# A change to a kernel

A Trainium2 kernel in raw Bass. Each change is traced through the code before it is run; then its result is given, and at the end why.

## The inputs

The reference program's inputs, by name, type and shape:

~~~text
x: float32 [64, 128, 256]
adj: int32 [128, 128]
L0_gnn_W: float32 [256, 128]
L0_gnn_a: float32 [2, 128, 1]
L0_ffn_Wq: float32 [256, 512]
L0_ffn_Wgate: float32 [256, 4]
L0_ffn_Wk: float32 [256, 512]
L0_ffn_Wv: float32 [256, 512]
L0_ffn_Wb: float32 [256, 8]
L0_ffn_Wa: float32 [256, 8]
L0_ffn_A_log: float32 [8]
L0_ffn_dt_bias: float32 [8]
L0_ffn_Wg: float32 [256, 512]
L0_ffn_o_norm_weight: float32 [64]
L0_ffn_Wo: float32 [512, 256]
L1_gnn_Wq: float32 [256, 256]
L1_gnn_bq: float32 [256]
L1_gnn_Wk: float32 [256, 256]
L1_gnn_bk: float32 [256]
L1_gnn_Wv: float32 [256, 256]
L1_gnn_bv: float32 [256]
L1_gnn_Wo: float32 [256, 256]
L1_gnn_bo: float32 [256]
L1_ffn_expert_sel: float32 [32, 256]
L1_ffn_keys: float32 [32, 256, 128]
L1_ffn_values: float32 [32, 128, 256]
~~~

## The kernel

This version passes the check below. Parts that the changes do not touch are left out, as marked.

~~~python
from contextlib import ExitStack
import numpy as np
import concourse.bass as bass
from concourse import mybir
ALU = mybir.AluOpType
ACT = mybir.ActivationFunctionType
AX = mybir.AxisListType
F32 = mybir.dt.float32
BF16 = mybir.dt.bfloat16
I32 = mybir.dt.int32
U32 = mybir.dt.uint32
P = 128
D = 256
F1 = 128
H = 8
DK = 64
# ... lines 17 to 33 left out
OFFD = BK * NB_ * (NB_ - 1) // 2
# ... lines 35 to 40 left out
class Count:
    def __init__(self, ctx, nc, name, per, unit=1, again=False):
        self.sem = ctx.enter_context(nc.semaphore(name))
        self.per, self.unit, self.first = per, unit, int(again)
    def at(self, turn, k):
        assert k or self.first or (isinstance(turn, int) and turn)
        return turn * (self.per * self.unit) + (k * self.unit + self.first)
def start_at_one(engine, counts):
    for count in counts:
# ... lines 50 to 53 left out
        self.count, self.engine, self.turn, self.k = count, engine, turn, 0
# ... lines 55 to 62 left out
def hold(engine):
    engine.nop(nofuse=True)
def constants(nc, ctx, dram):
    def sb(name, shape, dt=F32):
        return ctx.enter_context(nc.sbuf_tensor(name, shape, dt))
# ... lines 68 to 70 left out
        "before": sb("before", [P, P], BF16),
        "ones_bf": sb("ones_bf", [P, P], BF16),
        "ones": sb("ones", [P, P]),
        "after": sb("after", [P, P]),
# ... lines 75 to 96 left out
    made = c["made"] = ctx.enter_context(nc.semaphore("const_made"))
    zeroed = ctx.enter_context(nc.semaphore("const_zeroed"))
    params = ctx.enter_context(nc.semaphore("params_loaded"))
    steps = ctx.enter_context(nc.semaphore("const_steps"))
    acted = ctx.enter_context(nc.semaphore("const_exp"))
    reached = ctx.enter_context(nc.semaphore("const_reached"))
    with nc.Block() as block:
        @block.sync
        def _(sp):
# ... lines 106 to 110 left out
        def _(pool):
# ... lines 112 to 137 left out
        def _(act):
# ... lines 139 to 141 left out
        def _(dve):
# ... lines 143 to 174 left out
def phase_rows(nc, c, dram, NB):
# ... lines 176 to 178 left out
    def sb(name, shape, dt=F32):
        return ctx.enter_context(nc.sbuf_tensor(name, shape, dt))
    def count(name, per, unit=1, again=False):
        counts.append(Count(ctx, nc, "a_" + name, per, unit, again))
        return counts[-1]
    with ctx:
# ... lines 185 to 191 left out
        mv = sb("a_mv", [P, U, 2])
        var = sb("a_var", [P, U])
        rstd = sb("a_rstd", [P, U])
        xn = sb("a_xn", [P, U, D])
# ... lines 196 to 268 left out
        w_in = ctx.enter_context(nc.semaphore("a_w_in"))
        att_ready = ctx.enter_context(nc.semaphore("a_att_ready"))
# ... lines 271 to 273 left out
        rstd_ready = count("rstd_ready", 2)
# ... lines 275 to 322 left out
        with nc.Block() as block:
            @block.sync
            def _(sp):
# ... lines 326 to 397 left out
            def _(pe):
# ... lines 399 to 408 left out
                with pe.Fori(0, TURNS) as it:
# ... lines 410 to 497 left out
                    for u in range(U):
# ... lines 499 to 507 left out
                        for t in range(2):
                            prods = ps[:, u, 0:HG].rearrange("p g (t k a i) -> p t g k a i", t=2, k=NB_, a=2)
                            for k in range(NB_):
                                rows = slice(P * t + BK * k, P * t + BK * k + BK)
                                for q in range(HQ):
                                    for g in range(HG):
                                        h = HQ * g + q
                                        part = slice(DK * (h % 2), DK * (h % 2) + DK)
# ... lines 516 to 519 left out
            def _(act):
                a = nc.scalar
                with act.Fori(0, TURNS) as it:
# ... lines 523 to 540 left out
                    for n, bank in enumerate((1, 2, 0, 1)):
                        for u in range(U):
                            act.wait_ge(proj_ps.sem, proj_ps.at(it, n * U + u + 1))
                            a.activation(tanh[:, u, n], ps[:, u, bank], ACT.Tanh, scale=0.5).then_inc(tanh_ready.sem, 1)
# ... lines 545 to 549 left out
                    for at, (n, u) in enumerate(PERMUTED):
# ... lines 551 to 562 left out
                        if n < 2:
                            dst = vs[:, u, n]
                        elif n == 6:
                            dst = krow[:, u]
                        else:
                            which, half = (0, n - 2) if n < 4 else (1, n - 4)
                            dst = kqT[:, u, which, 2 * half:2 * half + 2]
                        a.activation(dst, ps[:, u, n % 3], ACT.Copy).then_inc(perm_sb.sem, 1)
# ... lines 571 to 586 left out
            def _(pool):
                g = nc.gpsimd
                def deviations(it, n):
                    pool.wait_ge(var_ready.sem, var_ready.at(it, n + 1))
                    g.tensor_tensor(rstd[:], var[:], c["minus_half"][:, 0:U], ALU.pow).then_inc(rstd_ready.sem, 1)
# ... lines 592 to 625 left out
            def _(dve):
# ... lines 627 to 634 left out
                def layernorm(src, it, n):
# ... lines 636 to 642 left out
                    v.tensor_scalar(var[:], mv[:, :, 1], LN_EPS, None, ALU.add).then_inc(var_ready.sem, 1)
                    dve.wait_ge(rstd_ready.sem, rstd_ready.at(it, n + 1))
                    if n == 0:
                        dve.wait_ge(x1nT_ps.sem, x1nT_ps.at(it, 0))
                    for u in range(U):
                        v.tensor_scalar(xn[:, u], src[:, u], mv[:, u, 0:1], rstd[:, u:u + 1],
                                        ALU.subtract, ALU.mult).then_inc(xn_ready.sem, 1)
# ... lines 650 to 654 left out
                def turn(it, following):
                    chain = Chain(dve_step, dve, it)
                    def project(first, last):
                        for n in range(first, last):
                            for u in range(U):
                                dve.wait_ge(tanh_ready.sem, tanh_ready.at(it, n * U + u + 1))
                                dst = (qk[:, u, 0], qk[:, u, 1], vv[:, u], gg[:, u])[n]
                                v.scalar_tensor_tensor(dst, tanh[:, u, n], 1.0, ps[:, u, (1, 2, 0, 1)[n]], ALU.add,
                                                       ALU.mult).then_inc(proj_sb.sem, 1)
# ... lines 664 to 687 left out
                    v.tensor_tensor(ez[:, :, 0:E0], sm_proj[:, :, 0:E0], lmax[:].unsqueeze(2).to_broadcast([P, U, E0]),
                                    ALU.subtract)
# ... lines 690 to 726 left out
                    project(0, 2)
# ... lines 728 to 742 left out
                    project(2, 4)
# ... lines 744 to 751 left out
                    chain.done(v.tensor_tensor(onehot[:], from_e[:, :, :, 0:E0], from_e[:, :, :, 1:E0 + 1], ALU.subtract))
# ... lines 753 to 767 left out
                    for u in range(U):
                        dve.wait_ge(decay_ready.sem, decay_ready.at(it, u + 1))
                        for n, dst in enumerate((acomp, pcomp)):
                            last = v.tensor_tensor(dst[:, u].rearrange("p g t k i -> p (g t k) i"),
# ... lines 772 to 779 left out
        with nc.Block() as block:
            @block.gpsimd
            def _(pool):
                for semaphore in [w_in, att_ready] + [each.sem for each in counts]:
                    pool.sem_clear(semaphore)
def phase_mix(nc, c, dram, NB):
    ctx = ExitStack()
    counts = []
    def sb(name, shape, dt=F32):
        return ctx.enter_context(nc.sbuf_tensor(name, shape, dt))
    def count(name, per, unit=1, again=False):
        counts.append(Count(ctx, nc, "c_" + name, per, unit, again))
        return counts[-1]
# ... lines 793 to 798 left out
    with ctx:
# ... lines 800 to 841 left out
        ps = ctx.enter_context(nc.psum_tensor("c_ps", [P, 8, 512], F32))
        pulled = ps[:, 0:HG, 0:NB_ * DK].rearrange("p g (k d) -> p k g d", d=DK)
        solved = ps[:, 2:2 + HG, 0:NB_ * DK].rearrange("p g (k d) -> p k g d", d=DK)
        FILL = 4
        w_in = ctx.enter_context(nc.semaphore("c_w_in"))
# ... lines 847 to 885 left out
        betas_loaded = ctx.enter_context(nc.semaphore("b_betas_loaded"))
        betas_ps = ctx.enter_context(nc.semaphore("b_betas_ps"))
        betas_sb = ctx.enter_context(nc.semaphore("b_betas_sb"))
        x_made = ctx.enter_context(nc.semaphore("b_x_made"))
# ... lines 890 to 900 left out
        def multiply_on(waits, engine, steps, lo, hi, prod, at, s):
# ... lines 902 to 906 left out
            row = x_of[:, s:s + 1, lo:hi, 0:cols].to_broadcast([P, rows, hi - lo, cols])
            waits.wait_ge(steps.sem, steps.at(at, 2 * (s % SET)))
            engine.tensor_tensor(p, factor, row, ALU.mult).then_inc(steps.sem, 1)
        def subtract_on(waits, engine, steps, lo, hi, prod, at, s):
# ... lines 911 to 916 left out
            engine.tensor_tensor(below, below, p, ALU.subtract).then_inc(steps.sem, 1)
        def key_part(q):
            return slice(DK * (q % 2), DK * (q % 2) + DK)
# ... lines 920 to 923 left out
        def block_cols(k):
            return slice(HK * k, HK * k + HK)
        def head_cols(k, g):
            return slice(HK * k + DK * g, HK * k + DK * g + DK)
# ... lines 928 to 944 left out
        def part(place, ahead):
# ... lines 946 to 950 left out
        with nc.Block() as block:
            @block.sync
            def _(sp):
# ... lines 954 to 977 left out
                def load_systems(g):
                    sp.dma_start(a_in[:], dram["acomp"][bass.ds(g * GROUP, GROUP)].rearrange("b p t h i -> p b (t h) i")).then_inc(a_loaded.sem, 16)
                def store_inverse(g):
                    sp.dma_start(dram["inv"][bass.ds(g * GROUP, GROUP)].rearrange("b p t h i -> p b (t h i)"),
                                 inv_out[:].rearrange("p (b s) i -> p b (s i)", b=GROUP)).then_inc(inv_stored.sem, 16)
                def turn(it, before, following, place):
# ... lines 984 to 994 left out
                    if part(place, IN) == GROUP - 1 and works(place, IN + 1):
# ... lines 996 to 998 left out
                    if following is not None:
                        if part(place, 1) == 0:
# ... lines 1001 to 1020 left out
                    if part(place, OUT) == GROUP - 1 and works(place, OUT):
# ... lines 1022 to 1047 left out
            def _(pe):
                mm, tr = nc.tensor.matmul, nc.tensor.transpose
                def products(it, t):
                    pe.wait_ge(kq_in[t].sem, kq_in[t].at(it, 1))
                    hold(pe)
                    for k in range(NB_ - 1):
                        at, n = off_at(k, k + 1), P - BK * (k + 1)
                        for q in range(HQ):
                            for g in range(HG):
                                dst = ps[quad(held(q, g)), FILL + 2 + g, 0:2 * OFFD].rearrange("p (a s) -> p a s", a=2)
                                last = mm(dst[:, :, at:at + n], kqT[key_part(q), t, 0, pair_of(q, g), BK * k:BK * k + BK],
# ... lines 1059 to 1075 left out
                def solve(it, t, k, src):
                    for q in range(HQ):
                        for g in range(HG):
                            last = mm(solved[quad(held(q, g)), k, g], inv[quad(q), t, NB_ * g + k], src[quad(q), DK * g:DK * g + DK],
# ... lines 1080 to 1111 left out
                def project(it):
                    pe.wait_ge(yT_ready.sem, yT_ready.at(it, 1))
                    for k in range(4):
                        last = mm(ps[:, FILL, 0:D], yT[:, k], wo[:, k], start=k == 0, stop=k == 3)
                    last.then_inc(out_ps.sem, 1)
# ... lines 1117 to 1176 left out
                def turn(it, before, following, entering, leaving):
# ... lines 1178 to 1224 left out
                    if before is not None:
                        project(before)
# ... lines 1227 to 1239 left out
                def tail(it):
# ... lines 1241 to 1250 left out
                    project(it)
# ... lines 1252 to 1265 left out
            def _(act):
# ... lines 1267 to 1282 left out
                def stage_systems(it, place):
                    act.wait_ge(a_loaded.sem, a_loaded.at(group(place, IN), 1))
                    act.wait_ge(sys_ps.sem, sys_ps.at(it + (IN - 1), 1))
                    now = slice(SET * part(place, IN), SET * part(place, IN) + SET)
                    a.activation(a_now[:], a_in[:].rearrange("p b s i -> p i (b s)")[:, now], ACT.Copy).then_inc(a_ready.sem, 1)
                def keep_inverse(at, bank, now, stored_before):
# ... lines 1289 to 1291 left out
                    rows = slice(SET * now, SET * now + SET)
# ... lines 1293 to 1298 left out
                def turn(it, before, following, place):
                    take(it, 0, 0)
                    if before is not None:
                        out_sb(before, 1)
                    take(it, 0, 1)
                    if before is not None:
                        rows0(before)
                    take(it, 0, 2)
                    if works(place, IN):
                        stage_systems(it, place)
                    take(it, 0, 3)
                    if before is not None:
                        squares(before)
                    act.wait_ge(state_ps.sem, state_ps.at(it, 1))
                    a.activation(state[:].rearrange("p x g d -> p (x g) d"), ps[:, 0:4, 0:DK], ACT.Copy).then_inc(state_ready.sem, 1)
                    take(it, 1, 0)
                    take(it, 1, 1)
                    if works(place, OUT):
                        keep_inverse(it + OUT, FILL + 3, part(place, OUT), group(place, OUT) if part(place, OUT) == 0 else None)
                    if before is not None:
                        y_sb(before)
                    take(it, 1, 2)
                    out_sb(it, 0)
                    take(it, 1, 3)
# ... lines 1323 to 1330 left out
            def _(pool):
# ... lines 1332 to 1352 left out
                def hand_back(at, now, of):
# ... lines 1354 to 1357 left out
                    rows = slice(SET * now, SET * now + SET)
                    scale = betas[:, bass.ds(of, 1)].rearrange("p a (k r) -> p (a r) k", k=NB_)[:, rows]
                    g.tensor_tensor(x_now[:].rearrange("p r (k c) -> p r k c", c=BK), x_of[:, rows],
                                    scale.unsqueeze(3).to_broadcast([P, SET, NB_, BK]), ALU.mult).then_inc(x_ready.sem, 1)
# ... lines 1362 to 1381 left out
                def second_half(it, place):
                    now = part(place, SOLVED)
                    for s in range(2 if now else 0, SET):
                        step(it + SOLVED, SET * now + s)
                def first_half(it, place):
                    now = part(place, SOLVED + 1)
# ... lines 1388 to 1392 left out
                def turn(it, before, following, place):
                    pool.wait_ge(krow_in.sem, krow_in.at(it, 2))
                    if before is not None:
                        pool.wait_ge(state_ps.sem, state_ps.at(before, 1))
                    g.tensor_tensor(krow_edge[:].rearrange("p (k h d) -> p k h d", k=NB_, d=DK), krow[:].rearrange("p (k h d) -> p k h d", k=NB_, d=DK),
                                    edge[:, 0:NB_ * HG].rearrange("p (k h) -> p k h", k=NB_).unsqueeze(3).to_broadcast([P, NB_, HG, DK]),
                                    ALU.mult).then_inc(krow_ready.sem, 1)
                    if works(place, SOLVED):
                        second_half(it, place)
                    if following is not None:
                        pool.wait_ge(q_ready[1].sem, q_ready[1].at(it, 1))
                        decays(following)
                    if before is not None:
                        norms(before)
                    if works(place, SOLVED):
                        hand_back(it + SOLVED, part(place, SOLVED), group(place, SOLVED))
                    if works(place, SOLVED + 1):
                        first_half(it, place)
# ... lines 1411 to 1415 left out
            def _(dve):
# ... lines 1417 to 1427 left out
                def remainder(it, t, k):
                    dve.wait_ge(rest_ps.sem, rest_ps.at(it, t * (NB_ - 1) + k))
                    src = base1 if t else vs[:, 0]
                    v.tensor_tensor(by_head(rest[:]), by_head(src[:, block_cols(k)]), pulled[:, k], ALU.subtract).then_inc(rest_ready.sem, 1)
# ... lines 1432 to 1440 left out
                def normed(it):
# ... lines 1442 to 1461 left out
                def enter(at, bank, now, of):
                    dve.wait_ge(sys_ps.sem, sys_ps.at(at, 1))
                    if not isinstance(at, int) or at >= GROUP:
# ... lines 1465 to 1467 left out
                    v.tensor_tensor(a_sys[:, SET * now:SET * now + SET].rearrange("p i k c -> p i (k c)"), ps[:, bank].rearrange("p (n s) -> p n s", n=SET),
                                    betas[:, bass.ds(of, 1)].to_broadcast([P, SET, P]), ALU.mult).then_inc(sys_sb.sem, 1)
# ... lines 1470 to 1486 left out
                def turn(it, before, following, place):
                    at, now, solving = it + SOLVED, part(place, SOLVED), works(place, SOLVED)
                    later, then, starting = it + (SOLVED + 1), part(place, SOLVED + 1), works(place, SOLVED + 1) and part(place, SOLVED + 1)
# ... lines 1490 to 1518 left out
                    v.tensor_tensor(base1[:], vs[:, 1], from0[:], ALU.subtract).then_inc(base1_ready.sem, 1)
# ... lines 1520 to 1524 left out
                    if before is not None:
                        normed(before)
                    dve.wait_ge(base1_ready.sem, base1_ready.at(it, 1))
                    remainder(it, 1, 1)
                    if works(place, IN):
                        enter(it + IN, FILL + 2, part(place, IN), group(place, IN))
# ... lines 1531 to 1546 left out
                def tail(it):
                    rows1(it)
                    means(it)
                    normed(it)
# ... lines 1551 to 1556 left out
def phase_experts(nc, c, dram, NB):
# ... lines 1558 to 1563 left out
    def count(name, per, unit=1, again=False):
        counts.append(Count(ctx, nc, "e_" + name, per, unit, again))
        return counts[-1]
    def sb_in(stack):
        return lambda name, shape, dt=F32: stack.enter_context(nc.sbuf_tensor(name, shape, dt))
    with ctx:
        sb = sb_in(ctx)
        acc = sb("e_acc", [P, NB, D])
# ... lines 1572 to 1580 left out
        values_in = ctx.enter_context(nc.semaphore("e_values_in"))
        xs_rows = dram["sorted_x"].rearrange("e r d -> (e r) d")
        ys_rows = dram["sorted_y"].rearrange("t p d -> (t p) d")
        with ExitStack() as attention:
            sb = sb_in(attention)
            wqkv = sb("d_wqkv", [P, 3, 2, D])
            wo = sb("d_wo", [P, 2, D])
            wsel = sb("d_wsel", [P, 2, E1])
            bqk = sb("d_bqk", [P, 2, 2])
            bv = sb("d_bv", [P, D])
            bo = sb("d_bo", [P, D])
            x = sb("d_x", [P, 2, D])
            stats = sb("d_stats", [P, 2, 6])
# ... lines 1594 to 1599 stand in the diff
            qkT = sb("d_qkT", [P, 2, 2, P])
            vals = sb("d_vals", [P, 2, D])
            probs = sb("d_probs", [P, 2, H, P])
            neg_max = sb("d_neg_max", [P, H])
            psum = sb("d_psum", [P, H])
# ... lines 1605 to 1617 left out
            ps = attention.enter_context(nc.psum_tensor("d_ps", [P, 8, 512], F32))
            BOTH, HEADS, OUT = 4, 5, 7
            w_in = attention.enter_context(nc.semaphore("d_w_in"))
            zeros_made = attention.enter_context(nc.semaphore("d_zeros_made"))
            cleared = attention.enter_context(nc.semaphore("d_cleared"))
# ... lines 1623 to 1629 stand in the diff
            v_ps = count("v_ps", 1)
            v_sb = count("v_sb", 1)
            qk_ps = count("qk_ps", 1)
            qk_sb = count("qk_sb", 1)
            s_ps = count("s_ps", 1)
# ... lines 1635 to 1642 left out
            aoT_sb = count("aoT_sb", 1)
            out_ps = count("out_ps", 1)
            out_added = count("out_added", 1)
            sel_ps = count("sel_ps", 1)
            sig_ready = count("sig_ready", 1)
            picked_ready = count("picked_ready", 1)
            ranks_ps = count("ranks_ps", 1)
            settled = count("settled", 1)
            scattered = count("scattered", 2, 16)
            stats_step = count("stats_step", 1)
            mean_step = count("mean_step", 1)
            route_step = count("route_step", ROUTE_STEPS)
            settle_step = count("settle_step", SETTLE_STEPS)
            def has(s, ahead):
                return not isinstance(s, int) or 0 <= s + ahead < NB
            def loads_of(s, ahead, side):
                return s * 8 + (8 * ahead - 8 * side + 16)
            def pipeline(turn):
                PAIRS = (NB - 5) // 2
                for s in range(-3, 2):
                    turn(s, s % 2)
                def steady(engine):
                    with engine.Fori(0, PAIRS) as pair:
                        for parity in range(2):
                            turn(pair * 2 + (2 + parity), parity)
# ... lines 1668 to 1673 left out
            with nc.Block() as block:
                @block.sync
                def _(sp):
                    start_at_one(sp, counts)
                    def turn(it):
                        for n in range(2):
                            if not isinstance(it, int):
                                sp.wait_ge(normed.sem, normed.at(it * 2 + (n - 2), 1))
                                sp.wait_ge(residual_ready.sem, residual_ready.at(it * 2 + (n - 2), 1))
                                hold(sp)
                            sp.dma_start(x[:, n], dram["x2"][it * 2 + n]).then_inc(x_in[n].sem, 16)
                        if isinstance(it, int):
                            load_weights()
                            sp.wait_ge(zeros_made, 1)
                            sp.dma_start(dram["sorted_x"][:, 0:P].rearrange("e p d -> p e d"),
                                         zeros[:].unsqueeze(1).to_broadcast([P, E1, D])).then_inc(cleared, 16)
                        sp.dma_start(keys[:, :, bass.ds(it, 1)], dram["L1_ffn_keys"][bass.ds(it, 1)].rearrange("n (k p) f -> p k n f", p=P)).then_inc(values_in, 16)
                        sp.dma_start(values[:, bass.ds(it, 1)], dram["L1_ffn_values"][bass.ds(it, 1)].rearrange("n p f -> p n f")).then_inc(values_in, 16)
# ... lines 1692 to 1707 left out
                def _(pe):
                    mm, tr = nc.tensor.matmul, nc.tensor.transpose
                    pe.wait_ge(w_in, 16 * 9)
                    def score(s):
                        pe.wait_ge(qk_sb.sem, qk_sb.at(s, 1))
                        pe.wait_ge(v_sb.sem, v_sb.at(s, 1))
                        for h in range(H):
                            part = slice(D1 * (h % 4), D1 * (h % 4) + D1)
                            at = P * (h // 4)
                            last = mm(ps[:, h % 4, at:at + P], qkT[part, 0, h // 4], qkT[part, 1, h // 4], start=True, stop=True)
# ... lines 1718 to 1724 left out
                    def turn_rows(s, parity):
                        pe.wait_ge(normed.sem, normed.at(s + 2, 1))
                        for n, (here, rows) in enumerate(((has(s, -1), x3n[:, 1 - parity]), (has(s, 2), xn[:]))):
# ... lines 1728 to 1731 left out
                    def weigh(s, side):
                        pe.wait_ge(probsT_sb.sem, probsT_sb.at(s, 2))
                        for h in range(H):
                            part = slice(D1 * (h % 4), D1 * (h % 4) + D1)
                            last = mm(ps[part, OUT, P * (h // 4):P * (h // 4) + P], vals[:, side, D1 * h:D1 * h + D1], probsT[:, h],
# ... lines 1737 to 1742 left out
                    def project_values(s):
                        for k in range(2):
                            last = mm(ps[:, 1, D:2 * D], bothT[:, 1, k], wqkv[:, 2, k], start=k == 0, stop=k == 1)
                        last.then_inc(v_ps.sem, 1)
# ... lines 1747 to 1751 left out
                    def project(s):
                        for n in range(2):
                            for m in range(2):
                                for k in range(2):
                                    at = 2 * P * n + P * m
                                    last = mm(ps[:, BOTH, at:at + P], wqkv[:, n, k, P * m:P * m + P], bothT[:, 1, k],
                                              start=k == 0, stop=k == 1)
                        last.then_inc(qk_ps.sem, 1)
                    def ranks(s):
                        pe.wait_ge(picked_ready.sem, picked_ready.at(s, 1))
                        if has(s, 1):
# ... lines 1763 to 1766 left out
                    def turn(s, parity):
                        if has(s, 1):
                            score(s + 1)
                        if has(s, 0):
                            turn_probs(s, parity)
                        if has(s, -1) or has(s, 2):
                            turn_rows(s, parity)
                        if has(s, 0):
                            if has(s, -2):
                                pe.wait_ge(settled.sem, settled.at(s - 2, 1))
                            weigh(s, parity)
                        if has(s, -1) or has(s, 2):
                            pe.wait_ge(both_sb.sem, both_sb.at(s + 2, 1))
                        if has(s, 1):
                            pe.wait_ge(masked.sem, masked.at(s + 1, 1))
# ... lines 1782 to 1792 stand in the diff
                @block.scalar
                def _(act):
                    a = nc.scalar
                    act.wait_ge(w_in, 16 * 9)
                    def exponentials(s, side, heads):
                        for h in heads:
# ... lines 1799 to 1805 stand in the diff
                                a.activation(probsT[:, 4 * half:4 * half + 4], ps[:, HEADS + half], ACT.Copy).then_inc(probsT_sb.sem, 1)
                        here = [n for n, ahead in enumerate((-1, 2)) if has(s, ahead)]
                        if here:
                            part = slice(here[0], here[-1] + 1)
                            act.wait_ge(both_ps.sem, both_ps.at(s + 2, 1))
                            a.activation(bothT[:, part], ps[:, BOTH, D * here[0]:D * here[-1] + D], ACT.Copy).then_inc(both_sb.sem, 1)
                        if has(s, 1):
                            act.wait_ge(s_ready.sem, s_ready.at(s + 1, 1))
                            exponentials(s + 1, 1 - parity, range(2))
                        if has(s, 0):
                            act.wait_ge(pv_ps.sem, pv_ps.at(s, 1))
                            a.activation(aoT[:], ps[:, OUT, 0:D], ACT.Copy).then_inc(aoT_sb.sem, 1)
                        if has(s, -1):
                            act.wait_ge(sel_ps.sem, sel_ps.at(s - 1, 1))
                            a.activation(sig_e[:], ps[:, 3, D:D + E1], ACT.Exp, scale=-1.0).then_inc(sig_ready.sem, 1)
                        if has(s, 1):
                            exponentials(s + 1, 1 - parity, range(2, H)).then_inc(exp_ready.sem, 1)
                        if has(s, 2):
                            act.wait_ge(qk_ps.sem, qk_ps.at(s + 2, 1))
                            for n in range(2):
                                for m in range(2):
                                    at = 2 * P * n + P * m
                                    last = a.activation(qkT[:, n, m], ps[:, BOTH, at:at + P], ACT.Identity, bias=bqk[:, n, m:m + 1])
# ... lines 1829 to 1831 left out
                def _(pool):
                    g = nc.gpsimd
                    g.memset(zeros[:], 0.0).then_inc(zeros_made, 1)
                    def scatter(s, side):
                        pool.wait_ge(settled.sem, settled.at(s, 1))
                        hold(pool)
                        for n in range(2):
                            g.indirect_dma_start(xs_rows, bass.IndirectOffsetOnAxis(ap=row_now[:, side, n:n + 1], axis=0),
                                                 x3n[:, side], None).then_inc(scattered.sem, 16)
                    def residual(s, side):
                        pool.wait_ge(x_in[side].sem, loads_of(s, 0, side))
# ... lines 1843 to 1850 stand in the diff
                            heads = slice(4 * half, 4 * half + 4)
                            g.tensor_tensor(probs[:, side, heads], probs[:, side, heads], prec[:, heads].unsqueeze(2).to_broadcast([P, 4, P]),
                                            ALU.mult).then_inc(probs_ready.sem, 1)
                    def turn(s, parity):
                        if has(s, -2):
# ... lines 1856 to 1865 stand in the diff
                    pool.wait_ge(scattered.sem, scattered.at(NB, 0))
                @block.vector
                def _(dve):
                    v = nc.vector
                    def settle(s, side):
                        dve.wait_ge(ranks_ps.sem, ranks_ps.at(s, 1))
                        steps = Chain(settle_step, dve, s)
                        steps.done(v.tensor_tensor(row_e[:], ps[:, OUT, 0:E1], taken[:], ALU.add))
                        v.tensor_tensor(taken[:], ps[:, OUT, E1:2 * E1], taken[:], ALU.add)
                        steps.done(v.tensor_tensor(onehot[:], onehot[:], row_e[:].unsqueeze(1).to_broadcast([P, 2, E1]), ALU.mult))
                        steps.done(v.tensor_reduce(row_f[:], onehot[:], AX.X, ALU.add))
                        hold(dve)
                        v.tensor_copy(row_x[:, bass.ds(s, 1)].rearrange("p b n -> p (b n)"), row_f[:])
                        v.tensor_copy(row_now[:, side], row_f[:]).then_inc(settled.sem, 1)
                        steps.close()
                    def mask_scores(s, side):
                        dve.wait_ge(s_ps.sem, s_ps.at(s, 1))
                        for r in range(4):
                            last = v.scalar_tensor_tensor(probs[:, side, r:H:4], ps[:, r, 0:2 * P].rearrange("p (h k) -> p h k", h=2),
                                                          SCALE, c["adj_off"][:].unsqueeze(1).to_broadcast([P, 2, P]), ALU.mult, ALU.add)
                        last.then_inc(masked.sem, 1)
                        dve.wait_ge(masked.sem, masked.at(s, 1))
                        v.tensor_reduce(neg_max[:], probs[:, side], AX.X, ALU.max, negate=True).then_inc(s_ready.sem, 1)
                    def add_bias(s, side):
                        dve.wait_ge(v_ps.sem, v_ps.at(s, 1))
                        v.tensor_tensor(vals[:, side], ps[:, 1, D:2 * D], bv[:], ALU.add).then_inc(v_sb.sem, 1)
                    def route(s):
                        steps = Chain(route_step, dve, s)
                        dve.wait_ge(sig_ready.sem, sig_ready.at(s, 1))
                        steps.done(v.tensor_scalar(sig_d[:], sig_e[:], 1.0, None, ALU.add))
                        steps.done(v.reciprocal(sig[:], sig_d[:]))
                        carry(nc, c)
                        steps.done(v.max(top[:], sig[:]))
                        carry(nc, c)
                        steps.done(v.max_index(top_i[:], top[:], sig[:]))
                        hold(dve)
                        v.tensor_copy(weights[:, bass.ds(s, 1)].rearrange("p a c -> p (a c)"), top[:, 0:2])
                        v.tensor_copy(chosen[:, bass.ds(s, 1)].rearrange("p a c -> p (a c)"), top_i[:, 0:2])
                        steps.done(v.tensor_copy(row_f[:], top_i[:, 0:2]))
                        steps.done(v.tensor_tensor(onehot[:], c["row0"][:, 0:E1].unsqueeze(1).to_broadcast([P, 2, E1]),
                                                   row_f[:].unsqueeze(2).to_broadcast([P, 2, E1]), ALU.is_equal))
                        v.tensor_tensor(picked[:], onehot[:, 0], onehot[:, 1], ALU.add).then_inc(picked_ready.sem, 1)
                        steps.close()
                    def row(s):
                        return acc[:, bass.ds(s, 1)].rearrange("p a d -> p (a d)")
                    def add_residual(s):
                        dve.wait_ge(residual_ready.sem, residual_ready.at(s, 1))
                        dve.wait_ge(out_ps.sem, out_ps.at(s, 1))
                        hold(dve)
                        v.tensor_tensor(row(s), ps[:, OUT, D:2 * D], row(s), ALU.add).then_inc(out_added.sem, 1)
# ... lines 1916 to 1965 stand in the diff
                    v.tensor_tensor(earlier[:], numbers.unsqueeze(2).to_broadcast([P, E1, E1]), numbers.unsqueeze(1).to_broadcast([P, E1, E1]), ALU.is_gt)
                    dve.wait_ge(w_in, 16 * 9)
                    run(dve, turn)
        sb = sb_in(ctx)
        SLOTS = 4
        SIDES = 2
        STEP = SLOTS * SIDES
        SHIFTED = 4
        ps = ctx.enter_context(nc.psum_tensor("e_ps", [P, SIDES, 4, 512], F32))
# ... lines 1975 to 1992 left out
        with nc.Block() as block:
            @block.tensor
            def _(pe):
# ... lines 1996 to 2001 left out
            def _(dve):
# ... lines 2003 to 2008 left out
                steps.done(v.tensor_tensor(held_by[:], taken[:], home[:], ALU.subtract))
# ... lines 2010 to 2018 left out
                steps.done(v.tensor_tensor(row_at[:], slot, for_slots(start[:]), ALU.subtract))
                v.tensor_tensor(is_in[:], is_in[:], past[:], ALU.subtract)
# ... lines 2021 to 2025 left out
                v.scalar_tensor_tensor(shifts[:, 0], start[:], float(P), home[:], ALU.mult, ALU.subtract)
# ... lines 2027 to 2029 left out
                steps.done(v.scalar_tensor_tensor(shifts[:, 2], tiles[:], float(P), shifts[:, 2], ALU.mult, ALU.subtract))
# ... lines 2031 to 2034 left out
        sb = sb_in(ctx)
# ... lines 2036 to 2043 left out
        shift = sb("e_shift", [P, 3, 2 * SHIFTED])
# ... lines 2045 to 2065 left out
        with nc.Block() as block:
            @block.sync
            def _(sp):
                start_at_one(sp, expert_counts)
                def rows_at(it):
                    _, first = nc.values_load_multi_w_load_instructions(
                        tile_at[0:1, 0, bass.ds(it * STEP, STEP)], engines=[sp.engine], min_val=0, max_val=E1 * ROWS - P,
                        skip_runtime_bounds_check_because="a tile starts among an expert's rows")
                    return first
                def load(it):
                    first = rows_at(it)
                    for side in range(SIDES):
                        if not isinstance(it, int):
                            sp.wait_ge(xT_ps.sem, xT_ps.at(it - 1, side + 1))
                            hold(sp)
                        for q in range(SLOTS):
                            sp.dma_start(tile_x[:, side, q], xs_rows[bass.ds(first[side * SLOTS + q], P)]).then_inc(tiles_in[side].sem, 16)
                def turn(it, following):
                    if following is not None:
                        load(following)
                    for side in range(SIDES):
                        sp.wait_ge(y_sb[side].sem, y_sb[side].at(it, 1))
                        hold(sp)
                        sp.dma_start(dram["sorted_y"][bass.ds(it * STEP + side * SLOTS, SLOTS)].rearrange("q p d -> p q d"),
                                     tile_y[:, side]).then_inc(y_out[side].sem, 16)
# ... lines 2091 to 2094 left out
                with sp.Fori(0, SORT_TURNS) as it:
                    for side in range(SIDES):
                        sp.wait_ge(added.sem, added.at(it, side + 1))
                        hold(sp)
                        b = bass.ds(it * STEP + side * SLOTS, SLOTS)
                        sp.dma_start(dram["out"][b].rearrange("b p d -> p b d"), acc[:, b]).then_inc(stored.sem, 16)
                sp.wait_ge(stored.sem, stored.at(SORT_TURNS, 0))
            @block.tensor
            def _(pe):
                mm, tr = nc.tensor.matmul, nc.tensor.transpose
                pe.wait_ge(values_in, 16 * 2 * E1)
                with pe.Fori(0, TILE_TURNS) as it:
                    _, expert = nc.values_load_multi_w_load_instructions(
                        tile_at[0:1, 1, bass.ds(it * STEP, STEP)], engines=[pe.engine], min_val=0, max_val=E1 - 1,
# ... lines 2109 to 2117 left out
                    for side in range(SIDES):
                        pe.wait_ge(xT_sb.sem, xT_sb.at(it, side + 1))
                        for q in range(SLOTS):
                            e = expert[side * SLOTS + q]
                            for k in range(2):
                                last = mm(ps[:, side, 2, H1 * q:H1 * q + H1], tile_xT[:, side, q, k],
                                          keys[:, k, bass.ds(e, 1)].rearrange("p a f -> p (a f)"), start=k == 0, stop=k == 1)
# ... lines 2125 to 2130 left out
                    for side in range(SIDES):
                        pe.wait_ge(hiddenT_sb.sem, hiddenT_sb.at(it, side + 1))
                        for q in range(SLOTS):
                            e = expert[side * SLOTS + q]
                            last = mm(ps[:, side, q // 2, D * (q % 2):D * (q % 2) + D], hiddenT[:, side, q],
                                      values[:, bass.ds(e, 1)].rearrange("p a f -> p (a f)"), start=True, stop=True)
                        last.then_inc(y_ps.sem, 1)
            @block.scalar
            def _(act):
# ... lines 2140 to 2148 left out
            def _(pool):
# ... lines 2150 to 2152 left out
                with pool.Fori(0, SORT_TURNS) as it:
                    for side in range(SIDES):
                        pool.wait_ge(addressed.sem, addressed.at(it, side + 1))
                        hold(pool)
                        for q in range(SLOTS):
                            for n in range(2):
                                g.indirect_dma_start(got[n][:, side, q], None, ys_rows,
                                                     bass.IndirectOffsetOnAxis(ap=now[:, side, q, n:n + 1], axis=0)).then_inc(gathered[side].sem, 16)
            @block.vector
            def _(dve):
# ... lines 2163 to 2172 left out
                def rows_in_tiles(it):
                    steps = Chain(shift_step, dve, it)
                    b = bass.ds(it * SHIFTED, SHIFTED)
# ... lines 2176 to 2180 left out
                    steps.done(v.tensor_reduce(shift[:].rearrange("p s t -> p (s t)"), looked[:].rearrange("p s t e -> p (s t) e"), AX.X, ALU.add))
                    v.tensor_tensor(row_y[:], x_at, shift[:, 0], ALU.add)
                    steps.done(v.tensor_tensor(shift[:, 1], x_at, shift[:, 1], ALU.is_ge))
                    steps.done(v.tensor_tensor(shift[:, 2], shift[:, 2], shift[:, 1], ALU.mult))
                    steps.done(v.tensor_tensor(row_of[:, b].rearrange("p b n -> p (b n)"), row_y[:], shift[:, 2], ALU.add))
# ... lines 2186 to 2193 left out
                def address(it, side):
                    v.tensor_copy(now[:, side], row_of[:, bass.ds(it * STEP + side * SLOTS, SLOTS)]).then_inc(addressed.sem, 1)
                def add(it, side, following):
                    dve.wait_ge(gathered[side].sem, gathered[side].at(it, 2 * SLOTS))
                    for n, semaphore in enumerate((half_added, added)):
                        for q in range(SLOTS):
                            b = bass.ds(it * STEP + side * SLOTS + q, 1)
                            y = acc[:, b].rearrange("p a d -> p (a d)")
                            w = weights[:, b, n:n + 1].rearrange("p a c -> p (a c)")
                            last = v.scalar_tensor_tensor(y, got[n][:, side, q], w, y, ALU.mult, ALU.add)
                        last.then_inc(semaphore.sem, 1)
# ... lines 2205 to 2217 left out
def program(nc, ins, out, upto="E"):
    dram = dict(ins)
    NB = ins["x"].shape[0]
# ... lines 2221 to 2261 left out
~~~

## The check

Each version is built for the chip and then run in the instruction-level simulator with its race detector on. The run must end, and the outputs must be finite and agree with the reference within bounds. A version can fail by a data race, a semaphore race, a deadlock, NaN or inf, wrong values, a read of memory that it has not written, or a refusal by the build. The simulator fills memory that was never written with NaN and refuses most reads of bytes that still belong to an earlier tile. The race detector takes semaphore waits and drains, with what follows from them, as order. Queue order serves between TensorE's matmuls and transposes, except in the row-tile case below; on another engine it does not order a compute instruction's write after an earlier compute instruction's read, whatever the distance. It also counts as data races, when nothing orders them, two engines on one PSUM bank and 32-partition quadrant, reads included; two matmuls from different row tiles of one tiling mode into one bank and quadrant; and two Pool instructions in which different Q7 cores both read or both write the same 16 partitions, the cores being counted from each operand's start partition. A wait on an engine's compute instruction covers its earlier compute instructions. Most reads of SBUF or PSUM bytes last written under another tensor's name are refused, padding included.

## Change 1, to the kernel above

~~~diff
--- before.py
+++ after.py
@@ -1594,6 +1594,7 @@
             mv = sb("d_mv", [P, 2, 2])
             var = sb("d_var", [P, 2])
             rstd = sb("d_rstd", [P, 2])
+            shift = sb("d_shift", [P, 2])
             xn = sb("d_xn", [P, D])
             x3n = sb("d_x3n", [P, 2, D])
             bothT = sb("d_bothT", [P, 2, 2, P])
@@ -1623,7 +1624,8 @@
             x_in = [count("x%d_in" % n, 1, 16) for n in range(2)]
             residual_ready = count("residual_ready", 1)
             var_ready = count("var_ready", 1)
-            rstd_ready = count("rstd_ready", 1)
+            mean_ready = count("mean_ready", 1)
+            rstd_ready = count("rstd_ready", 2)
             normed = count("normed", 1)
             both_ps = count("both_ps", 1)
             both_sb = count("both_sb", 1)
@@ -1782,11 +1784,11 @@
                         if has(s, -1):
                             select(s - 1)
                         if has(s, 2):
-                            project_values(s + 2)
+                            project(s + 2)
                         if has(s, 0):
                             project_out(s)
                         if has(s, 2):
-                            project(s + 2)
+                            project_values(s + 2)
                         if has(s, -1):
                             ranks(s - 1)
                     run(pe, turn)
@@ -1799,7 +1801,22 @@
                             last = a.activation(probs[:, side, h], probs[:, side, h], ACT.Exp, bias=neg_max[:, h:h + 1],
                                                 accum_out=psum[:, h:h + 1])
                         return last
+                    def normalize(s, parity):
+                        act.wait_ge(rstd_ready.sem, rstd_ready.at(s + 3, 2))
+                        if has(s, 0) and has(s, -2):
+                            act.wait_ge(scattered.sem, scattered.at(s - 2, 2))
+                        both = []
+                        if has(s, 3):
+                            both.append((1, x[:, 1 - parity], xn[:]))
+                        if has(s, 0):
+                            both.append((0, acc[:, bass.ds(s, 1)].rearrange("p a d -> p (a d)"), x3n[:, parity]))
+                        hold(act)
+                        for n, src, dst in both:
+                            last = a.activation(dst, src, ACT.Identity, bias=shift[:, n:n + 1], scale=rstd[:, n:n + 1])
+                        last.then_inc(normed.sem, 1)
                     def turn(s, parity):
+                        if has(s, -1) or has(s, 2):
+                            normalize(s - 1, 1 - parity)
                         if has(s, 0):
                             for half in range(2):
                                 act.wait_ge(probsT_ps.sem, probsT_ps.at(s, half + 1))
@@ -1843,8 +1860,13 @@
                         hold(pool)
                         g.tensor_tensor(acc[:, bass.ds(s, 1)].rearrange("p a d -> p (a d)"), x[:, side], bo[:], ALU.add).then_inc(residual_ready.sem, 1)
                     def deviations(s, part):
+                        if not isinstance(s, int) or s > -3:
+                            pool.wait_ge(normed.sem, normed.at(s + 2, 1))
                         pool.wait_ge(var_ready.sem, var_ready.at(s + 3, 1))
                         g.tensor_tensor(rstd[:, part], var[:, part], c["minus_half"][:, part], ALU.pow).then_inc(rstd_ready.sem, 1)
+                        pool.wait_ge(rstd_ready.sem, rstd_ready.at(s + 3, 1))
+                        pool.wait_ge(mean_ready.sem, mean_ready.at(s + 3, 1))
+                        g.tensor_tensor(shift[:, part], mv[:, part, 0], rstd[:, part], ALU.mult).then_inc(rstd_ready.sem, 1)
                     def divide(s, side):
                         pool.wait_ge(prec_ready.sem, prec_ready.at(s, 1))
                         for half in range(2):
@@ -1856,10 +1878,10 @@
                             scatter(s - 2, parity)
                         if has(s, 3):
                             residual(s + 3, 1 - parity)
+                        if has(s, 1):
+                            divide(s + 1, 1 - parity)
                         if has(s, 0) or has(s, 3):
                             deviations(s, slice(0 if has(s, 0) else 1, 2 if has(s, 3) else 1))
-                        if has(s, 1):
-                            divide(s + 1, 1 - parity)
                     pool.wait_ge(cleared, 16)
                     pool.wait_ge(w_in, 16 * 9)
                     run(pool, turn)
@@ -1916,50 +1938,46 @@
                     def reciprocals(s):
                         dve.wait_ge(exp_ready.sem, exp_ready.at(s, 1))
                         v.reciprocal(prec[:], psum[:]).then_inc(prec_ready.sem, 1)
-                    def layernorms(s, parity):
+                    def moments(s, parity):
                         both = []
                         if has(s, 3):
-                            both.append((1, x[:, 1 - parity], xn[:]))
+                            both.append((1, x[:, 1 - parity]))
                         if has(s, 0):
-                            both.append((0, row(s), x3n[:, parity]))
+                            both.append((0, row(s)))
                         if has(s, 3):
                             dve.wait_ge(x_in[1 - parity].sem, loads_of(s, 3, 1 - parity))
                         if has(s, 0):
                             dve.wait_ge(out_added.sem, out_added.at(s, 1))
                         hold(dve)
-                        for n, src, dst in both:
+                        for n, src in both:
                             last = v.bn_stats(stats[:, n], src)
                         last.then_inc(stats_step.sem, 1)
                         dve.wait_ge(stats_step.sem, stats_step.at(s + 3, 1))
+                        if not isinstance(s, int) or s > -3:
+                            dve.wait_ge(rstd_ready.sem, rstd_ready.at(s + 2, 2))
                         carry(nc, c)
-                        for n, src, dst in both:
+                        for n, src in both:
                             last = v.bn_aggr(mv[:, n], stats[:, n])
                         last.then_inc(mean_step.sem, 1)
                         dve.wait_ge(mean_step.sem, mean_step.at(s + 3, 1))
-                        part = slice(min(n for n, _, _ in both), max(n for n, _, _ in both) + 1)
+                        part = slice(min(n for n, _ in both), max(n for n, _ in both) + 1)
                         v.tensor_scalar(var[:, part], mv[:, part, 1], LN_EPS, None, ALU.add).then_inc(var_ready.sem, 1)
+                        v.tensor_scalar(mv[:, part, 0], mv[:, part, 0], -1.0, None, ALU.mult).then_inc(mean_ready.sem, 1)
+                    def turn(s, parity):
+                        if has(s, 1):
+                            mask_scores(s + 1, 1 - parity)
+                        if has(s, -2):
+                            settle(s - 2, parity)
+                        if has(s, -1):
+                            route(s - 1)
                         if has(s, 1):
                             reciprocals(s + 1)
-                        dve.wait_ge(rstd_ready.sem, rstd_ready.at(s + 3, 1))
-                        if has(s, 0) and has(s, -2):
-                            dve.wait_ge(scattered.sem, scattered.at(s - 2, 2))
-                        hold(dve)
-                        for n, src, dst in both:
-                            last = v.tensor_scalar(dst, src, mv[:, n, 0:1], rstd[:, n:n + 1], ALU.subtract, ALU.mult)
-                        last.then_inc(normed.sem, 1)
-                    def turn(s, parity):
-                        if has(s, -2):
-                            settle(s - 2, parity)
-                        if has(s, 1):
-                            mask_scores(s + 1, 1 - parity)
-                        if has(s, 2):
-                            add_bias(s + 2, parity)
-                        if has(s, -1):
-                            route(s - 1)
                         if has(s, 0):
                             add_residual(s)
                         if has(s, 0) or has(s, 3):
-                            layernorms(s, parity)
+                            moments(s, parity)
+                        if has(s, 2):
+                            add_bias(s + 2, parity)
                     numbers = c["row0"][:, 0:E1]
                     v.tensor_scalar(taken[:], numbers, float(ROWS), None, ALU.mult)
                     v.tensor_scalar(home[:], numbers, float(ROWS), None, ALU.mult)
~~~

### Trace

1. The hunks in order.
- New `shift` buffer, [P, 2] F32 in SBUF, named "d_shift".
- New count `mean_ready` (1 per turn); `rstd_ready` goes from 1 to 2 per turn.
- PE: `project` (bank 4) and `project_values` (bank 1) swap around `project_out` (bank 7).
- ACT: new `normalize(s - 1, 1 - parity)` at the head of each turn. It reads x, acc, rstd, shift, writes xn and x3n, waits on `scattered`, and increments `normed`.
- Pool: `deviations` gains waits on `normed` and `mean_ready` and a second product into `shift`; `divide` moves before it.
- DVE: `layernorms` becomes `moments`. The normalizing ops and the waits on `rstd_ready.at(s + 3, 1)` and `scattered.at(s - 2, 2)` go; a wait on `rstd_ready.at(s + 2, 2)` and a negation of the mean come. The turn is now mask_scores, settle, route, reciprocals, add_residual, moments, add_bias.

2. Operands. `a.activation(dst, src, ACT.Identity, bias=shift[:, n:n + 1], scale=rstd[:, n:n + 1])` uses [P, 1] pointers in SBUF, which ScalarE accepts for bias and scale. The arithmetic is x·rstd + (−mean·rstd), the same value as (x − mean)·rstd. `shift` itself holds 8 bytes per partition in SBUF. Each part read was written by `deviations` with the same `slice(0 if has(s, 0) else 1, ...)`, so no unwritten half is read.

3. Counts of `rstd_ready`. At s = -3 the two increments reach 2, and `rstd_ready.at(0, 2)` = 2 in ACT turn -2. At s = 5, `at(8, 2)` = 18, after nine turns of two. At s = NB-1 the value is 2(NB+3), met in ACT turn NB. `normed` is incremented once for each s from -3 to NB-1. All consistent.

4. Can the later normalization close a cycle? In turn s, PE `turn_rows` waits for `normed.at(s + 2, 1)`, which is normalize(s-1), first in ACT turn s. That needs deviations(s-1) of Pool turn s-1, which needs moments(s-1). Pool `deviations(s)` waits for the same normalize(s-1). `divide(s + 1)` needs `prec_ready`, which DVE gives before `moments(s)`; `exp_ready(s + 1)` depends on PE select and weigh of turn s, which need Pool turn s-1 only. SP loads row i after normed index i-2, available in ACT turn i-4, while moments asks for row i in turn i-3. No cycle appears in the printed lines.

5. Overwrites of the small buffers. bn_aggr overwrites mv after `rstd_ready.at(s + 2, 2)`, so Pool's mean and var reads are over. rstd and shift are overwritten after `normed.at(s + 2, 1)`, so ACT's reads are over. The negation writes mv[..., 0] while the preceding var instruction reads mv[..., 1]: distinct bytes, and the earlier bn_aggr is covered by `mean_step`. Pool's product waits for `mean_ready` and its own first increment. These hold.

6. PSUM. `project_values(s + 2)` writes bank 1 after `masked.at(s + 1, 1)`; add_bias reads it after `v_ps`, and score(s + 2) waits for `v_sb.at(s + 2, 1)` before writing bank 1 again. Bank 4 is rewritten by the next turn_rows after score has waited for `qk_sb`. Bank 7 is shared by add_residual(s) and ranks(s-1); the wait under `if has(s, 1):` in ranks is left out, but add_residual still comes before anything on DVE that needs ranks(s-1). The swap itself adds no conflict visible here.

7. DVE neighbours. settle now directly precedes route, both using row_f and onehot. route passes several `steps.done(...)` before it writes row_f. The body of `done` is left out, but its use between dependent instructions, such as sig_d into reciprocal, requires it to wait, and such a wait covers settle's reads. mask_scores first is safe for neg_max: `s_ps(s + 1)` follows `qk_sb(s + 1)`, after ACT's exponentials(s). For prec, `exp_ready(s + 1)` follows `probsT_ps(s)`; the link from divide(s) into turn_probs stands in omitted lines.

8. Data reuse of x3n and xn. normalize(s) writes x3n[:, parity] after `scattered.at(s - 2, 2)`; xn's previous PE reader is covered by the `both_ps` wait in the preceding ACT turn. row_now[:, side] is rewritten by settle(s) after ranks_ps(s), which follows turn_rows(s + 1), normalize(s) and hence the `scattered` wait. If that wait means what it says, the reuse is sound.

9. Does that wait mean what it says? Every scatter increments one semaphore: `.then_inc(scattered.sem, 16)`, twice per s. Scatter(0) brings it to 32 and scatter(1) to 64. The new wait in normalize(2), ACT turn 3, is `scattered.at(0, 2)` = 32. Can scatter(1) be in flight then, before scatter(0) has landed? Scatter(1), Pool turn 3, waits only for `settled.at(1, 1)`. That comes from DVE turn 3: mask_scores(4) then settle(1). mask_scores(4) needs `s_ps(4)`, from PE turn 3, whose score waits for `qk_sb(4)` (ACT turn 2) and `v_sb(4)` (DVE turn 2). settle(1) needs ranks_ps(1), from PE turn 2, whose turn_rows waited for normalize(1) in ACT turn 2. normalize(1) has no completed scatter to wait for. Pool's own deviations(2) also waits for normalize(1) only.

10. Does the old order still exist somewhere? Formerly DVE waited for `scattered.at(0, 2)` in turn 2's layernorms, and settle(1) stood in DVE turn 3, so scatter(1) could be issued only after scatter(0) had fully completed. The diff deletes that DVE wait, and the ACT replacement in turn 3 is not before settle(1) or scatter(1). Pool's scatter body contains no wait on `scattered`. In general, scatter(s - 1) can overlap scatter(s - 2), while normalize(s) waits for 32(s - 1).

11. Could queue order save it? The Trainium skill's DMA page states that DMAs through one queue are not ordered in completion, and that two DMAs in flight sharing one semaphore can let a wait for the first pass on increments of the second. So 32 may be reached from one DMA of scatter(0) and one of scatter(1), or from partial engine counts. The wait can be met by different increments, and the x3n overwrite behind it loses its guarantee too. This occurs in a middle trip as well: at s = 10, wait 288, with scatter(8) and scatter(9) both possibly in flight.

12. Weighing. Counts, operands, PSUM order and small-buffer reuse hold on the printed lines. The fault left is `scattered`: one semaphore with two turns' scatters unordered ahead of a wait for the older one. The absent order is structural, whatever the timing, and a detector of ambiguous waits is expected to report it first. The overwritten x3n would be its consequence. The forecast is a semaphore race.

Verdict before the run: it fails with a semaphore race (chance of passing: 14 in 100).

### Result

The version failed with a semaphore race.

~~~text
SemaphoreRace: Pool (I-13818) increments semaphore 155:e_scattered from 32 to 48 and is not ordered after Activation (I-13559)'s wait for it >= 32, which can be met by Pool (I-13776) (incremented it to 16), Pool (I-13779) (incremented it to 32) and also by Pool (I-13779) (incremented it to 32) and this update: on hardware the wait may pass after either.
~~~

## Trying a fix

Steps 9 to 11 found it: Activation's I-13559 is the wait for 32, Pool's I-13776 and I-13779 are scatter(0), and I-13818 begins scatter(1). Each scatter must follow its predecessor's full count; Pool, the issuer, can enforce that with one wait on `scattered`.

~~~diff
--- before.py
+++ after.py
@@ -1851,4 +1851,6 @@
                     g.memset(zeros[:], 0.0).then_inc(zeros_made, 1)
                     def scatter(s, side):
+                        if has(s, -1):
+                            pool.wait_ge(scattered.sem, scattered.at(s - 1, 2))
                         pool.wait_ge(settled.sem, settled.at(s, 1))
                         hold(pool)
~~~

Scatter(s) is issued only after 32s, so its increments follow all those counted by the wait in `normalize(s + 1)`. In the loop's first trip the new wait is for 0, as is the existing one in `normalize(1)`; `at(s - 1, 2)` keeps k nonzero for the assertion. An earlier scatter needs nothing from a later one, so no cycle arises. The remaining risk is a data race in the reordered turns that the first message hid. Chance of passing: 83 in 100.

The patched version passed the check.

The run confirms that ordering the scatters removes the race and that no further fault shows in the check; the patched version was not run on a chip. It cures the fault, giving up overlap between successive scatters. "Each scatter must follow its predecessor's full count" is too strong: a semaphore per side, as `x_in` has, should also do. "In the loop's first trip the new wait is for 0" holds for scatter(0); scatter(1) waits for 32.

## Why change 1 failed

The rule is in the message and in the Trainium skill's DMA page: DMAs in flight that share a semaphore can satisfy an earlier one's wait. Before the change, DVE made the wait in `layernorms`, ahead of the next turn's `settle`, and so held back the next scatter. A chip could be harmed too: ACT could overwrite `x3n[:, parity]` while scatter(0) still reads it (not run).

The trace in hindsight. The forecast was right. Steps 9 and 10 decided it, and step 11's case, one DMA from each scatter, matches the message's second way to reach the count. Step 7 rested on the left-out body of `done` and left the `prec` link open, and step 6 rested on a wait in `ranks` that is not printed. The patched version keeps those orders, and the check found no fault in them. The x3n overwrite, named as a consequence, is gone there, since a later scatter can no longer help to meet the wait.

To carry over. When a wait on a DMA semaphore moves to another engine, check whether the old wait also held back the next DMA on that semaphore. If it did, and the moved wait still counts only the earlier DMAs, that next issue must be ordered after the earlier DMAs' full count, for example by a wait of its own or through another engine, or the moved wait must still come before it, or that next issue needs a separate semaphore.
